# A change to a kernel

A Trainium2 kernel in raw Bass. Each change is traced through the code before it is run; then its result is given, and at the end why.

## The inputs

From the reference program:

~~~python
kernel_name = 'mk_seq_postln_d1_jaxref_r8_af30f6'
~~~

The reference program's inputs, by name, type and shape:

~~~text
L0_attn_x: float32 [2, 512, 256]
L0_attn_W_qkvz: float32 [256, 12288]
L0_attn_W_ba: float32 [256, 64]
L0_attn_conv_w: float32 [8192, 4]
L0_attn_dt_bias: float32 [32]
L0_attn_A_log: float32 [32]
L0_attn_norm_w: float32 [128]
L0_attn_W_out: float32 [4096, 256]
L0_ffn_Wr: float32 [256, 12]
L0_ffn_br: float32 [12]
L0_ffn_w1: float32 [12, 256, 640]
L0_ffn_b1: float32 [12, 640]
L0_ffn_w2: float32 [12, 640, 256]
L0_ffn_b2: float32 [12, 256]
L0_ffn_Wp1: float32 [256, 128]
L0_ffn_bp1: float32 [128]
L0_ffn_Wp2: float32 [128, 1]
L0_ffn_bp2: float32 [1]
~~~

## The kernel

This version passes the check below. Parts that the changes do not touch are left out, as marked.

~~~python
from contextlib import ExitStack
from dataclasses import dataclass
from typing import Callable
import concourse.bass as bass
from concourse import mybir
from concourse.alu_op_type import AluOpType as ALU
F32 = mybir.dt.float32
F16 = mybir.dt.float16
BF16 = mybir.dt.bfloat16
I32 = mybir.dt.int32
U32 = mybir.dt.uint32
ACT = mybir.ActivationFunctionType
AX = mybir.AxisListType.X
P = 128
B, S, H = 2, 512, 256
NK, NV, D = 16, 32, 128
R = NV // NK
HT = H // P
M = B * S // P
CH = S // P
U = M * R
TAPS = 4
EPS = 1e-6
LN_EPS = 1e-5
LEVELS = 5
GATES = 6
LNBETA, GAMMA, KAPPA, TOTAL, LOGG_HIGH, LOGG_LOW = range(GATES)
# ... lines 28 to 31 left out
SCALE = 64.0
ORDER = [
    (1, "kk", 0), (1, "load", "z"), (1, "aT", 0), (1, "kk", 1),
# ... lines 35 to 50 stand in the diff
    (1, "sq", 0), (0, "sqo", 0), (1, "p", (2, 0)), (0, "su", 2),
    (0, "pdl", 2), (1, "p", (1, 1)), (0, "sqo", 1), (1, "y", (3, 0)),
    (1, "turn", (2, 0)), (0, "oT", 1), (0, "ks", 3), (0, "qs", 3),
# ... lines 54 to 71 left out
    (0, "low", 2), (0, "low", 3), (1, "res", 2), (1, "Z", 0),
    (1, "once", 2), (1, "kd", 1), (2, "silu", 0), (1, "aL", 3),
    (0, "op", 2), (2, "decay", 1), (0, "op", 3),
# ... lines 75 to 85 stand in the diff
    ("p", (1, 1)): 6, ("y", (3, 0)): 3, ("turn", (2, 0)): 7, ("ks", 3): 2, ("qs", 3): 4,
    ("y", (2, 1)): 5, ("turn", (1, 1)): 6, ("p", (3, 0)): 7, ("p", (2, 1)): 5, ("y", (4, 0)): 6,
    ("solve", 3): 7, ("turn", (3, 0)): 3, ("decay", 0): 4, ("y", (3, 1)): 2, ("pdl", 3): 7,
# ... lines 89 to 96 left out
FIRST = [
# ... lines 98 to 102 left out
    (0, "v", (0, 1)), (0, "gl", 2), (0, "kd", 0), (0, "gl", 3),
    (0, "proj", 0), (0, "decay", 0), (0, "silu", 0), (0, "load", "out"),
    (0, "sq", 0), (0, "pT", 0), (0, "decay", 1), (1, "load", "qkv"),
# ... lines 106 to 117 stand in the diff
    (0, "turn", (1, 1)), (0, "p", (3, 0)), (0, "y", (2, 1)), (0, "y", (4, 0)),
    (0, "turn", (3, 0)), (0, "p", (2, 1)), (0, "unit", 3), (1, "gl", 0),
    (0, "turn", (2, 1)), (1, "decay", 0), (1, "tap", 1), (0, "pT", 2),
# ... lines 121 to 131 left out
    (0, "res", 3), (0, "Z", 0), (0, "once", 2), (0, "Z", 1),
    (1, "v", (1, 1)), (1, "kT", 1), (1, "silu", 0), (1, "decay", 1),
    (0, "Z", 2), (1, "kk", 0), (0, "once", 3), (1, "aT", 0),
# ... lines 135 to 148 stand in the diff
    (1, "turn", (2, 0)), (2, "gl", 0), (1, "y", (3, 0)), (1, "p", (1, 1)),
    (0, "ks", 3), (0, "qs", 3), (2, "gl", 1), (1, "p", (3, 0)),
    (0, "sqo", 2), (2, "gc", 0), (1, "y", (2, 1)), (1, "aL", 2),
# ... lines 152 to 172 left out
LAST = [
    (15, "load", "qkv"), (14, "kk", 0), (14, "gl", 3), (14, "load", "out"),
    (14, "aT", 0), (13, "Z", 2), (14, "kk", 1), (13, "split", "out"),
    (13, "once", 1), (14, "aT", 1), (13, "res", 3), (13, "solve", 0),
# ... lines 177 to 192 stand in the diff
    (14, "p", (2, 0)), (13, "su", 2), (13, "pdl", 2), (13, "sqo", 2),
    (14, "load", "z"), (14, "p", (1, 1)), (14, "y", (3, 0)), (14, "turn", (2, 0)),
    (13, "ks", 3), (13, "qs", 3), (14, "y", (2, 1)), (14, "p", (3, 0)),
# ... lines 196 to 213 left out
    (14, "turn", (4, 1)), (14, "Z", 0), (13, "low", 3), (14, "once", 2),
    (13, "op", 2), (15, "silu", 0), (15, "decay", 1), (15, "kk", 0),
    (15, "kk", 1), (14, "Z", 2), (13, "op", 3), (15, "aT", 0),
# ... lines 217 to 230 stand in the diff
    (14, "su", 2), (15, "turn", (2, 0)), (15, "p", (1, 1)), (15, "y", (3, 0)),
    (15, "unit", 0), (14, "pdl", 2), (14, "ks", 3), (15, "p", (3, 0)),
    (15, "y", (2, 1)), (15, "turn", (1, 1)), (14, "sum", 0), (14, "qs", 3),
# ... lines 234 to 273 left out
def attention(nc, ins, y_tok, const, ones, ident16, zero, bank, sb, sem, experts):
    Z0 = sb("Z0", [P, U, P], F16)
# ... lines 276 to 279 left out
    aH = sb("aH", [P, U, P], F16)
    X0 = sb("X0", [P, U, P], F16)
    aT = sb("aT", [P, 2, 4, P])
# ... lines 283 to 286 left out
    sq = sb("sq", [P, B * S])
    Y = sb("Y", [P, 2, U // 2, P // 2], F16)
    ymask = sb("ymask", [P, LEVELS, P // 2])
# ... lines 290 to 295 stand in the diff
    kkm = sb("kkm", [P, 2, 2, 2, P])
    k_tok = sb("k_tok", [P, 2, M, P])
    Z = sb("Z", [P, U, P])
# ... lines 299 to 301 left out
    pT = sb("pT", [P, 2, U, P])
# ... lines 303 to 315 left out
    out16 = sb("out16", [P, 2, R, H], F16)
    w_out = sb("w_out", [P, R, H])
    sqo = sb("sqo", [P, 2, B, R, P])
    ss = sb("ss", [P, M])
# ... lines 320 to 329 stand in the diff
    logg_half = once[:].rearrange("p g u t -> p (g u t)")
    xT = Z[:].rearrange("p u t -> p (u t)").rearrange("p (a t) -> p a t", a=HT)
    logg_all = oo[:, 0:2].rearrange("p u t -> p (u t)")
# ... lines 333 to 339 stand in the diff
    x16_high, x16_low, made, gate_step = map(sem, ("x16_high", "x16_low", "made", "gate_step"))
    qkv_high, qkv_low, z_high, z_low, out_high, out_low = map(sem, (
        "qkv_high", "qkv_low", "z_high", "z_low", "out_high", "out_low"))
    tap_in = [sem(f"tap_in{par}") for par in range(2)]
    oT_in = [sem(f"oT_in{g}") for g in range(4)]
    full = {b: sem(f"bank{b}_full") for b in range(2, 8)}
    free = {b: sem(f"bank{b}_free") for b in range(2, 8)}
    proj_full, tap0_done, tap_done, silu_done, sq_done, rs_ready = map(sem, (
# ... lines 348 to 354 stand in the diff
    kd_ready, sq_out, sum_done, rso_ready, gated, oo_high, oo_low = map(sem, (
        "kd_ready", "sq_out", "sum_done", "rso_ready", "gated", "oo_high", "oo_low"))
    def at_bank(step, x):
        return bank[:, BANK[step, x]]
    def latest(n, uses, besides):
        last = {}
# ... lines 361 to 367 left out
    def is_full(eng, n, *uses):
        for b, k in latest(n, uses, None):
            eng.wait_ge(full[b], k + 1)
    def is_free(eng, n, *uses, taking=None):
        for b, k in latest(n, uses, taking and BANK[taking]):
            eng.wait_ge(free[b], k + 1)
# ... lines 374 to 379 left out
    def filled(ins, step, x):
        ins.then_inc(full[BANK[step, x]], 1)
    def freed(ins, step, x):
        ins.then_inc(free[BANK[step, x]], 1)
    def half16(x):
        return x.bitcast(F16).rearrange("p (u t) -> p u t", u=8)
    def quads(x):
        return x.rearrange("p (a c) -> p a c", a=4)
# ... lines 388 to 395 left out
    def sync(sp):
        w_dram = ins["W_qkvz"].rearrange("(a p) (n c) -> n p a c", p=P, n=NK)
        o_dram = ins["W_out"].rearrange("(n r p) h -> n p r h", p=P, n=NK)
        def columns(b):
            return slice(b * S, (b + 1) * S)
        def load(n, par, which):
            if which == "qkv":
# ... lines 403 to 407 left out
                sp.dma_start(taps[:, par], ins["taps"][n]).then_inc(tap_in[par], 16)
# ... lines 409 to 412 left out
            else:
                if after(n, 1):
                    sp.wait_ge(out_low, n)
                sp.dma_start(w_out[:], o_dram[n]).then_inc(wo_in, 16)
# ... lines 417 to 419 left out
        def clear(i):
# ... lines 421 to 423 left out
            sp.dma_start(rows, zero[:].unsqueeze(1).broadcast_to([P, rows.shape[1], P])).then_inc(zeroed, 16)
        xT_dram = ins["xT"].rearrange("(a p) t -> p a t", p=P)
        sp.dma_start(w_ba, ins["W_ba"].rearrange("(a p) n -> p a n", p=P)).then_inc(ba_in, 16)
        sp.dma_start(xT[:, :, columns(0)], xT_dram[:, :, columns(0)]).then_inc(xT_in[0], 16)
        load(0, 0, "qkv")
        sp.dma_start(xT[:, :, columns(1)], xT_dram[:, :, columns(1)]).then_inc(xT_in[1], 16)
# ... lines 430 to 436 stand in the diff
            if n == NK - 1 and g == 0:
                is_full(sp, NK - 1, ("norm", 0), ("decay", 3), *(("v", (r, h)) for r in range(R) for h in range(2)))
                sp.wait_ge(sq_done, NK)
# ... lines 440 to 460 left out
    def tensor(pe):
        mm, turn = nc.tensor.matmul, nc.tensor.transpose
        def take(n, step, x):
            b, k = place(n, step, x)
            if after(k, 1):
                pe.wait_ge(free[b], k)
            elif b in GATE_BANKS:
                pe.wait_ge(gate_step, 16)
            return bank[:, b]
# ... lines 470 to 537 left out
        def products(n, par, g):
            is_free(pe, n, ("kT", g // 2), taking=("kk", g))
            pe.wait_ge(silu_done, 4 * n + 4)
            out = take(n, "kk", g)
            for j in range(2):
                m = 2 * g + j
                mm(out[:, j * 2 * P:j * 2 * P + P], kT[:, par, m], kT[:, par, m], start=True, stop=True)
# ... lines 545 to 568 stand in the diff
            for j in range(8):
                u = 8 * h + j
                cols = X0[:, u].rearrange("p (q w b) -> p q w b", w=2, b=b)[:, :, 0]
                last = mm(out[:, j * 64:(j + 1) * 64], aH[:, u], cols, start=True, stop=True)
# ... lines 573 to 579 stand in the diff
            filled(last, "p", lh)
        def turn_level(n, par, lh):
            l, h = lh
# ... lines 583 to 635 left out
        def ks(n, par, c):
            through_state(n, par, "ks", c, kT)
        def qs(n, par, c):
            through_state(n, par, "qs", c, qT)
        def solve(n, par, c):
# ... lines 641 to 649 left out
        def su(n, par, c):
# ... lines 651 to 664 left out
        def output(n, par, g):
# ... lines 666 to 669 left out
            for j in range(2):
                for r in range(R):
                    for i, (o, w) in enumerate(PARTS):
                        last = mm(out[:, j * H:(j + 1) * H], oT[:, g % 2, o, 2 * j + r], out16[:, w, r, :],
# ... lines 674 to 680 stand in the diff
    def scalar(act):
        do = nc.scalar.activation
        def high_x(b):
            act.wait_ge(xT_in[b], 16)
            do(x16[:, 0, :, b * S:(b + 1) * S], xT[:, :, b * S:(b + 1) * S], ACT.Copy).then_inc(x16_high, 1)
        def second_half():
            high_x(1)
        def gate_terms():
            act.wait_ge(gate_step, 5)
            do(gsc[:, 2:4], gsc[:, 2:4], ACT.Exp, scale=-1.0).then_inc(gate_step, 1)
            act.wait_ge(gate_in, 48)
# ... lines 692 to 703 left out
        def split(n, par, which):
            if which == "qkv":
# ... lines 706 to 708 left out
                do(qkv16[:, 0], w_qkv[:], ACT.Copy, scale=SCALE).then_inc(qkv_high, 1)
            elif which == "z":
                act.wait_ge(wz_in, 16 * n + 16)
                is_full(act, n, ("z", 3, 1))
                do(z16[:, 0], w_z[:], ACT.Copy, scale=SCALE).then_inc(z_high, 1)
            else:
                act.wait_ge(wo_in, 16 * n + 16)
# ... lines 716 to 722 stand in the diff
                act.wait_ge(tap_in[par], 8 * (n - par) + 16)
            if i == 0:
                is_full(act, n, ("v", (1, 0), 1), ("v", (1, 1), 1))
# ... lines 726 to 735 left out
        def silu(n, par, t):
            i = TILES.index(t)
            act.wait_ge(tap_done, 12 * n + 3 * i + 3)
            if t:
                do(con[:, i % 2], con[:, i % 2], ACT.Silu, scale=1.0 / SCALE).then_inc(silu_done, 1)
# ... lines 741 to 779 left out
            freed(last, "decay", g)
        def high_part(n, par, g):
            act.wait_ge(unit_ready, 4 * n + g + 1)
# ... lines 783 to 790 stand in the diff
            is_full(act, n, ("turn", lh))
            src = at_bank("turn", lh).rearrange("p (q b) -> p q b", b=b)
            dst = Z0[:, 8 * h:8 * h + 8].rearrange("p u t -> p (u t)")\
                .rearrange("p (q w b) -> p q w b", w=2, b=b)[:, :, 1]
            freed(do(dst, src, ACT.Copy), "turn", lh)
        def residual(n, par, g):
            is_full(act, n, ("res", g), ("Z", g, 1))
            do(res0[:, g], quads(at_bank("res", g)), ACT.Copy, scale=-1.0).then_inc(res_high, 1)
# ... lines 799 to 809 left out
        def qs(n, par, c):
# ... lines 811 to 813 left out
            for b in range(B):
                for r in range(R):
                    at = slice((b * R + r) * P, (b * R + r + 1) * P)
                    last = do(qss[:, c % 2, b, r], at_bank("qs", c)[:, at], ACT.Copy,
                              scale=gc[:, par, GAMMA, b * CH + c, r:r + 1])
            freed(last, "qs", c)
        def solve(n, par, c):
            is_full(act, n, ("solve", c), ("pdl", c - 1) if c else ("pdl", CH - 1, 1))
            freed(do(dl[:].rearrange("p b r d -> p (b r d)"), at_bank("solve", c), ACT.Copy,
                     scale=-1.0 if c else 1.0), "solve", c)
# ... lines 824 to 842 left out
        def weigh(n, par, g):
# ... lines 844 to 846 left out
            do(oo16[:, g, 0], oo[:, 4 * g:4 * g + 4], ACT.Copy).then_inc(oo_high, 1)
# ... lines 848 to 856 left out
    def vector(dve):
        tt, ts, stt = nc.vector.tensor_tensor, nc.vector.tensor_scalar, nc.vector.scalar_tensor_tensor
        nc.vector.memset(ones[:], 1.0).then_inc(made, 1)
        def low_x(b):
            dve.wait_ge(x16_high, b + 1)
            at = slice(b * S, (b + 1) * S)
            tt(x16[:, 1, :, at], xT[:, :, at], x16[:, 0, :, at], ALU.subtract).then_inc(x16_low, 1)
        def second_half():
# ... lines 865 to 877 stand in the diff
            rows = ba_v.rearrange("p (m n k) -> p m n k", m=M, n=NK)
            dve.wait_ge(gate_step, 1)
            nc.vector.tensor_copy(ba_v, bank[:, GATE_BANKS[0]]).then_inc(gate_step, 1)
            dve.wait_ge(gate_step, 2)
            ts(gsc[:, 0], rows[:, :, :, 0:R], -1.0, None, ALU.mult).then_inc(gate_step, 1)
            bias = dtA[:, 0].rearrange("p (n r) -> p n r", n=NK).unsqueeze(1).broadcast_to([P, M, NK, R])
            tt(gsc[:, 1], rows[:, :, :, R:2 * R], bias, ALU.add).then_inc(gate_step, 1)
            dve.wait_ge(gate_step, 4)
            stt(out=soft, in0=arg, scalar=-1.0, in1=arg, op0=ALU.mult, op1=ALU.max).then_inc(gate_step, 1)
            dve.wait_ge(gate_step, 8)
            stt(out=soft, in0=arg, scalar=0.0, in1=soft, op0=ALU.max, op1=ALU.add).then_inc(gate_step, 1)
            ts(dtA[:, 1], dtA[:, 1], -1.0, None, ALU.mult).then_inc(gate_step, 1)
# ... lines 890 to 895 left out
        def gate_args():
            dve.wait_ge(gate_step, 12)
            dve.wait_ge(made, 2)
            tt(kappa_arg, bank[:, GATE_BANKS[1], 256:512].rearrange("p (n u) -> p n u", n=NK),
               gates[:, :, LNBETA].rearrange("p n m r -> p n (m r)"), ALU.add).then_inc(gate_step, 1)
            logg16 = logg_half[:, 0:NK * U]
            nc.vector.tensor_copy(lower16[:], lower)
            ts(logg16, logg_all, -60000.0, None, ALU.max).then_inc(made, 1)
# ... lines 904 to 906 left out
            stt(out=gates[:, :, LOGG_LOW].rearrange("p n m r -> p n (m r)"),
                in0=logg_all.rearrange("p (n u) -> p n u", n=NK), scalar=-60000.0,
                in1=logg16.rearrange("p (n u) -> p n u", n=NK), op0=ALU.max, op1=ALU.subtract).then_inc(made, 1)
# ... lines 910 to 912 left out
        def split(n, par, which):
            if which == "qkv":
                dve.wait_ge(qkv_high, n + 1)
                stt(out=qkv16[:, 1], in0=w_qkv[:], scalar=SCALE, in1=qkv16[:, 0],
                    op0=ALU.mult, op1=ALU.subtract).then_inc(qkv_low, 1)
            elif which == "z":
                dve.wait_ge(z_high, n + 1)
                stt(out=z16[:, 1], in0=w_z[:], scalar=SCALE, in1=z16[:, 0],
                    op0=ALU.mult, op1=ALU.subtract).then_inc(z_low, 1)
            else:
# ... lines 923 to 929 stand in the diff
            dve.wait_ge(tap0_done, 4 * n + i + 1)
            for k in range(1, TAPS):
                if k > 1:
                    dve.wait_ge(tap_done, 12 * n + 3 * i + k - 1)
                out = batches(con[:, i % 2])[:, :, k:]
                stt(out=out, in0=bank[:, 0:B, 0:S - k], scalar=taps[:, par, t, TAPS - 1 - k:TAPS - k],
                    in1=out, op0=ALU.mult, op1=ALU.add).then_inc(tap_done, 1)
# ... lines 937 to 955 left out
        def products(n, par, g):
# ... lines 957 to 960 left out
            kk = at_bank("kk", g).rearrange("p (m k t) -> p m k t", m=2, k=2)
            freed(tt(kkm[:, g % 2], kk, const[:, 1:3].unsqueeze(1).broadcast_to([P, 2, 2, P]), ALU.mult), "kk", g)
        def factor(n, par, g):
            is_free(dve, n, ("kk", g), ("decay", g))
            if after(n, 1) or g >= 2:
                dve.wait_ge(aL_ready, 4 * n + g - 1)
            tt(aT[:, g % 2].rearrange("p (m r) d -> p m r d", m=2),
# ... lines 968 to 976 stand in the diff
            freed(tt(Y[:, h], at_bank("y", lh).rearrange("p (u k) -> p u k", u=8),
                     ymask[:, l].unsqueeze(1).broadcast_to([P, 8, P // 2]), ALU.mult), "y", lh)
        def p_level(n, par, lh):
# ... lines 980 to 989 left out
        def ks(n, par, c):
# ... lines 991 to 999 left out
        def su(n, par, c):
            if c == 0:
                is_full(dve, n, ("su", c), ("ks", CH - 1, 1), ("qs", CH - 1, 1))
                freed(nc.vector.tensor_copy(St[:].rearrange("p b r d -> p (b r d)"), at_bank("su", c)), "su", c)
# ... lines 1004 to 1021 left out
        def sum_squares(n, par, c):
# ... lines 1023 to 1025 left out
            nc.vector.tensor_reduce(sso[:].rearrange("p (b c r) -> p b c r", b=B, c=CH)[:, :, c], sqo[:, c % 2],
                                    AX, ALU.add).then_inc(sum_done, 1)
            if c == CH - 1:
                dve.wait_ge(sum_done, 5 * n + CH)
                s = sso[:].rearrange("p (m r) -> p m r", r=R)
                stt(out=s, in0=s, scalar=1.0 / P, in1=epsw[:, par].unsqueeze(2).broadcast_to([P, M, R]),
                    op0=ALU.mult, op1=ALU.add).then_inc(sum_done, 1)
# ... lines 1033 to 1052 left out
        run(dve, {"split": split, "tap": tap, "gc": gate_copy, "norm": norm, "tok": tok, "kk": products,
                  "aT": factor, "st": start, "y": y_level, "p": p_level, "res": residual, "ks": ks, "su": su,
                  "pdl": pdl, "sum": sum_squares, "weigh": weigh, "op": output},
            then={("split", "qkv"): second_half, ("tap", 1): gate_terms, ("tok", 1): gate_args})
# ... lines 1057 to 1070 stand in the diff
            pool.wait_ge(gc_ready, n + 1)
            is_full(pool, n, ("decay", g - 2) if g >= 2 else ("decay", g + 2, 1))
            for k, which in enumerate((LOGG_HIGH, LOGG_LOW)):
# ... lines 1074 to 1083 left out
        def unit_part(n, par, g):
            pool.wait_ge(aT_ready, 4 * n + g + 1)
            nc.gpsimd.affine_select(out=aT[:, g % 2], in_=aT[:, g % 2], pattern=[[0, 4], [1, P]], base=0,
                                    channel_multiplier=-1, compare_op=ALU.not_equal, fill=1.0)\
                .then_inc(unit_ready, 1)
        def low_part(n, par, g):
            pool.wait_ge(aH_ready, 4 * n + g + 1)
            tt(aL[:, 4 * g:4 * g + 4], aT[:, g % 2], aH[:, 4 * g:4 * g + 4], ALU.subtract).then_inc(aL_ready, 1)
# ... lines 1092 to 1101 left out
        def low_outputs(n, par, g):
            pool.wait_ge(oo_high, 4 * n + g + 1)
            tt(oo16[:, g, 1], oo[:, 4 * g:4 * g + 4], oo16[:, g, 0], ALU.subtract).then_inc(oo_low, 1)
# ... lines 1105 to 1148 left out
def feed_forward(nc, ins, y, const, ones, ident16, bank, out_dram, sb, sem):
# ... lines 1150 to 1161 left out
    before = sb("before", [P, E, E])
# ... lines 1163 to 1221 left out
    ident, strict = const[:, 0], const[:, 1]
# ... lines 1223 to 1225 left out
    zeroed = sem("zeroed")
    w_in = [sem(f"w_in{e}") for e in range(E)]
    wr_in, par_in, wp1_in, stored = map(sem, ("wr_in", "par_in", "wp1_in", "stored"))
    w_high, w_low = sem("w_high"), sem("w_low")
    norm_step, rstd_ready, y_ready, yT_full, yT_evac, y16_high, y16_low, y16_out = map(sem, (
        "norm_step", "rstd_ready", "y_ready", "yT_full", "yT_evac", "y16_high", "y16_low", "y16_out"))
    route, logits_full, chosen, placed, hot_low, hot_high, ids_full, slots = map(sem, (
        "route", "logits_full", "chosen", "placed", "hot_low", "hot_high", "ids_full", "slots"))
    chance, weight, weighed, shares_full, tile_known, bias_made = map(sem, (
        "chance", "weight", "weighed", "shares_full", "tile_known", "bias_made"))
    gate_parts, gT_full, gT_evac, b2_parts, b_full, b_evac, b1_full, b1_ready = map(sem, (
        "gate_parts", "gT_full", "gT_evac", "b2_parts", "b_full", "b_evac", "b1_full", "b1_ready"))
    gathered = [sem(f"gathered{i}") for i in range(GB)]
    turned = [sem(f"turned{i}") for i in range(XB)]
    added = [sem(f"added{i}") for i in range(2)]
    back = [sem(f"back{g}") for g in range(4)]
    h_full, h_evac, h_sum, h_high, h_low, o_full, o_evac = map(sem, (
        "h_full", "h_evac", "h_sum", "h_high", "h_low", "o_full", "o_evac"))
    consts_made, power_made, share_made = map(sem, ("consts_made", "power_made", "share_made"))
    joined, summed, mixed, first_mixed, means_made, centred = map(sem, (
        "joined", "summed", "mixed", "first_mixed", "means_made", "centred"))
    pool_full, pool_made, hidden_full, hidden_made, phi_full, phi_exp, phi_step, phi_made = map(sem, (
# ... lines 1248 to 1264 left out
        at = slice(ms.start, ms.stop)
        nc.gpsimd.tensor_tensor(rstd[:, at], rstd[:, at], power[:, at], ALU.pow).then_inc(rstd_ready, 1)
    def norm_apply(dve, i, ms, done):
        dve.wait_ge(rstd_ready, i + 1)
        for m in ms:
            nc.vector.tensor_scalar(y[:, m], y[:, m], mv[:, m, 0:1], rstd[:, m:m + 1],
                                    ALU.subtract, ALU.mult).then_inc(done, 1)
    def rows_of(g):
        return range(2 * g, 2 * g + 2)
    def load_expert(eng, e):
        eng.dma_start(raw(e), ins["w"][e]).then_inc(w_in[e], 16)
# ... lines 1276 to 1278 left out
    def load(sp):
        sp.dma_start(wr[:], ins["Wr"].rearrange("(a p) e -> p a e", p=P)).then_inc(wr_in, 16)
        sp.dma_start(br[:], ins["br"].partition_broadcast(P)).then_inc(wr_in, 16)
        sp.dma_start(index[:], ins["index"]).then_inc(wr_in, 16)
        sp.dma_start(before[:], ins["before"].partition_broadcast(P)).then_inc(wr_in, 16)
        sp.dma_start(b1p[:], ins["b1p"]).then_inc(par_in, 16)
        sp.dma_start(b1e[:], ins["b1"]).then_inc(par_in, 16)
        sp.dma_start(b2[:], ins["b2"]).then_inc(par_in, 16)
        sp.dma_start(bp1[:], ins["bp1"].rearrange("(p a) -> p a", a=1)).then_inc(par_in, 16)
# ... lines 1288 to 1306 left out
        nc.scalar.activation(part(e, w, 0), raw_part(e, w), ACT.Copy, scale=SCALE).then_inc(w_high, 1)
# ... lines 1308 to 1356 left out
        mm, turn = nc.tensor.matmul, nc.tensor.transpose
# ... lines 1358 to 1543 left out
        do = nc.scalar.activation
# ... lines 1545 to 1625 left out
    def vector(dve):
        tt, ts, stt = nc.vector.tensor_tensor, nc.vector.tensor_scalar, nc.vector.scalar_tensor_tensor
# ... lines 1628 to 1655 left out
        tt(ew[:], best[:, :, 0:TOPK], best[:, :, 0:1].broadcast_to([P, M, TOPK]), ALU.subtract).then_inc(chance, 1)
# ... lines 1657 to 1665 left out
        link(stt(out=sums[:, 0], in0=first_of[:], scalar=float(P), in1=index[:, EXTRA_SLOT], op0=ALU.mult, op1=ALU.add))
        dve.wait_ge(placed, 2)
        pos = bank[:, POS_BANK, 0:M * E].rearrange("p (m e) -> p m e", m=M)
        link(stt(out=weigh[:], in0=pos, scalar=float(P), in1=sums[:, 0].unsqueeze(1).broadcast_to([P, M, E]),
                 op0=ALU.is_ge, op1=ALU.mult))
# ... lines 1671 to 1680 left out
        tt(hi_hot, index[:, IOTA][:, 0:SPARSE].unsqueeze(1).broadcast_to([P, spots, SPARSE]),
           tile_k[:].rearrange("p k m -> p (k m)").unsqueeze(2).broadcast_to([P, spots, SPARSE]), ALU.is_equal).then_inc(hot_high, 1)
        for k in range(TOPK):
            tt(low_hot[:, k * M:(k + 1) * M], index[:, IOTA].unsqueeze(1).broadcast_to([P, M, P]),
               low_k[:, k].unsqueeze(2).broadcast_to([P, M, P]), ALU.is_equal).then_inc(hot_low, 1)
        dve.wait_ge(ids_full, 1)
        tokens = bank[:, ID_BANK, 0:SPARSE]
        ts(gidx[:], tokens, -1.0, 0.0, ALU.add, ALU.max).then_inc(slots, 1)
        link(ts(gsh[:], tokens, 0.0, index[:, SPARE], ALU.is_equal, ALU.mult))
        stt(out=sidx[:], in0=tokens, scalar=-1.0, in1=gsh[:], op0=ALU.add, op1=ALU.add).then_inc(slots, 1)
# ... lines 1691 to 1702 left out
        tt(best[:, :, 0:TOPK], ew[:], ew[:, :, 0:1].broadcast_to([P, M, TOPK]), ALU.subtract).then_inc(weight, 1)
# ... lines 1704 to 1709 left out
        red(weigh[:], prod[:].rearrange("p k m e -> p m e k"), AX, ALU.add).then_inc(weighed, 1)
# ... lines 1711 to 1718 left out
        tt(b1s[:], b1p[:], share[:].unsqueeze(2).broadcast_to([P, E, IT]), ALU.mult).then_inc(share_made, 1)
        ts(gsh[:, 0:E], share[:], 1.0 / SCALE, None, ALU.mult).then_inc(share_made, 1)
        def shares_of():
# ... lines 1722 to 1727 left out
            ts(gsh[:, E:SPARSE], gsh[:, E:SPARSE], 1.0 / SCALE, None, ALU.mult).then_inc(share_made, 1)
# ... lines 1729 to 1733 left out
        def gate_parts_of():
            dve.wait_ge(par_in, 96)
            link(tt(weigh[:], sel16[:], share[:].unsqueeze(1).broadcast_to([P, M, E]), ALU.mult))
            ts(gate16[:, 0], weigh[:], SCALE, None, ALU.mult).then_inc(gate_parts, 1)
# ... lines 1738 to 1741 left out
            stt(out=b2_16[:, 1], in0=b2[:], scalar=SCALE, in1=b2_16[:, 0], op0=ALU.mult, op1=ALU.subtract).then_inc(b2_parts, 1)
        def biases_in():
            dve.wait_ge(b1_full, 1)
            ts(b1d[:].rearrange("p t j -> p (t j)"), bank[:, ROW_BANK, 0:IT * DYN], SCALE, None, ALU.mult).then_inc(b1_ready, 1)
        def hidden(j):
            for half, (c, d) in enumerate(((0, 2 * P), (2 * P, I))):
# ... lines 1748 to 1756 left out
                stt(out=h.rearrange("p (t c) -> p t c", c=P), in0=rest[:, c // P:d // P, 1], scalar=gsh[:, j:j + 1],
                    in1=h.rearrange("p (t c) -> p t c", c=P), op0=ALU.mult, op1=ALU.add).then_inc(h_sum, 1)
            for half, (c, d) in enumerate(((0, 2 * P), (2 * P, I))):
                h = h32[:, j % 2, c:d]
                if j >= E:
                    dve.wait_ge(h_sum, 2 * (j - E) + half + 1)
                    ts(h16[:, j % 2, 0, c:d], h, 0.0, None, ALU.max).then_inc(h_high, 1)
            for half, (c, d) in enumerate(((0, 2 * P), (2 * P, I))):
                h = h32[:, j % 2, c:d]
                dve.wait_ge(h_high, 2 * j + half + 1)
                if j < E:
                    tt(h16[:, j % 2, 1, c:d], h, h16[:, j % 2, 0, c:d], ALU.subtract).then_inc(h_low, 1)
# ... lines 1769 to 1771 left out
        def scaled_rows(j):
# ... lines 1773 to 1776 left out
            red(osb[:, j % OB], out.rearrange("p (w h) -> p h w", w=2), AX, ALU.add).then_inc(o_evac, 1)
# ... lines 1778 to 1794 left out
        ts(bp2[:], bp2[:], -1.0, None, ALU.mult).then_inc(phi_step, 1)
        def join(g):
# ... lines 1797 to 1799 left out
            tt(facc[:, at], facc[:, at], gated_b2[:, at], ALU.add).then_inc(joined, 1)
# ... lines 1801 to 1805 left out
        def early_exit(b):
            f = phi[:, b:b + 1]
            dve.wait_ge(phi_exp, b + 1)
            ts(f, f, 1.0, None, ALU.add).then_inc(phi_step, 1)
# ... lines 1810 to 1812 left out
            ts(f, f, 0.7, -0.8, ALU.is_gt, ALU.mult).then_inc(phi_step, 1)
            dve.wait_ge(phi_step, 3 * b + 4)
            ts(f, f, 1.0, 1.0 / SCALE, ALU.add, ALU.mult).then_inc(phi_made, 1)
            dve.wait_ge(phi_made, b + 1)
        def mix(ms):
            for m in ms:
                stt(out=y[:, m], in0=facc[:, m], scalar=phi[:, m // CH:m // CH + 1], in1=y[:, m],
                    op0=ALU.mult, op1=ALU.add).then_inc(summed, 1)
# ... lines 1821 to 1832 left out
        ts(means[:], mv[:, 0:CH, 0], -1.0, None, ALU.mult).then_inc(means_made, 1)
# ... lines 1834 to 1840 left out
    def gpsimd(pool):
# ... lines 1842 to 1849 left out
        def scatter(j):
# ... lines 1851 to 1855 left out
            nc.gpsimd.indirect_dma_start(out=sums_dram[j % 2], out_offset=by_row(ap=sidx[:, j:j + 1].bitcast(U32), axis=0),
                                         in_=osb[:, j % OB], in_offset=None, compute_op=ALU.add).then_inc(added[j % 2], 16)
# ... lines 1858 to 1869 left out
            norm_power(pool, g + 4, rows_of(g))
    return Experts(load_early, load_next, load, load_late, high, low, normalise, sync, tensor, scalar, vector, gpsimd,
                   zeroed, clear_rows)
# ... lines 1873 to 1879 stand in the diff
        bank = ctx.enter_context(nc.psum_tensor("bank", [P, 8, 512], F32))
        def sem(name):
            return ctx.enter_context(nc.semaphore(name))
        def buffers(stack):
            return lambda name, shape, dtype=F32: stack.enter_context(nc.sbuf_tensor(name, shape, dtype))
        with ExitStack() as stack:
            experts = feed_forward(nc, ins, y, const, ones, ident16, bank, out, buffers(stack), sem)
        with ExitStack() as stack:
            sync, tensor, scalar, vector, gpsimd = attention(nc, ins, y, const, ones, ident16, zero, bank, buffers(stack), sem, experts)
# ... lines 1889 to 1906 left out
                def _(pool):
                    gpsimd(pool)
                    experts.gpsimd(pool)
# ... lines 1910 to 1916 stand in the diff
        row, col = np.indices((P, P // 2))
        ymask[:, l] = (row // (2 * b) == col // b) & (row % (2 * b) >= b)
    e, f = np.indices((E, E))
# ... lines 1920 to 1928 left out
def kernel(**inputs):
# ... lines 1930 to 1953 left out
    ins = {k: nc.dram_tensor("in_" + k, a.shape, F32, kind="ExternalInput").ap() for k, a in arrays.items()}
# ... lines 1955 to 1958 left out
~~~

## The check

Each version is built for the chip and then run in the instruction-level simulator with its race detector on. The run must end, and the outputs must be finite and agree with the reference within bounds. A version can fail by a data race, a semaphore race, a deadlock, NaN or inf, wrong values, a read of memory that it has not written, or a refusal by the build. The simulator fills memory that was never written with NaN and refuses most reads of bytes that still belong to an earlier tile.

## Change 1, to the kernel above

~~~diff
--- before.py
+++ after.py
@@ -35,16 +35,16 @@
     (1, "aT", 1), (0, "split", "z"), (0, "split", "out"), (0, "Z", 2),
     (0, "once", 1), (0, "res", 3), (1, "aH", 0), (1, "kk", 2),
     (0, "solve", 0), (1, "gl", 3), (1, "aH", 1), (1, "decay", 2),
-    (0, "Z", 1), (1, "st", 0), (0, "su", 0), (1, "st", 1),
+    (0, "Z", 1), (1, "st", 0), (0, "su", 0), (1, "st", 1), (1, "x0", 0),
     (1, "aT", 2), (0, "pdl", 0), (1, "decay", 3), (0, "ks", 1),
-    (1, "y", (0, 0)), (1, "x0", 0), (1, "kk", 3), (1, "aH", 2),
+    (1, "y", (0, 0)), (1, "kk", 3), (1, "aH", 2),
     (1, "pT", 0), (1, "aT", 3), (1, "unit", 0), (0, "solve", 1),
     (0, "once", 3), (1, "p", (0, 0)), (1, "unit", 1), (0, "qs", 1),
     (1, "st", 2), (1, "aL", 0), (0, "su", 1), (1, "pT", 1),
     (1, "aL", 1), (1, "y", (1, 0)), (0, "pdl", 1), (1, "unit", 2),
     (1, "aH", 3), (2, "load", "qkv"), (1, "turn", (0, 0)), (1, "unit", 3),
-    (1, "st", 3), (0, "Z", 3), (1, "p", (1, 0)), (1, "pT", 2),
-    (0, "ks", 2), (1, "y", (0, 1)), (2, "split", "qkv"), (1, "x0", 1),
+    (1, "st", 3), (0, "Z", 3), (1, "p", (1, 0)), (1, "x0", 1), (1, "pT", 2),
+    (0, "ks", 2), (1, "y", (0, 1)), (2, "split", "qkv"),
     (0, "qs", 2), (0, "oT", 0), (0, "solve", 2), (1, "turn", (1, 0)),
     (1, "p", (0, 1)), (0, "kd", 2), (1, "v", (1, 1)), (1, "y", (2, 0)),
     (1, "v", (1, 0)), (1, "y", (1, 1)), (1, "turn", (0, 1)), (1, "aL", 2),
@@ -75,11 +75,11 @@
 ]
 BANK = {
     ("kk", 0): 6, ("kk", 1): 4, ("Z", 2): 3, ("once", 1): 6, ("res", 3): 2,
-    ("kk", 2): 5, ("solve", 0): 4, ("decay", 2): 7, ("Z", 1): 6, ("st", 0): 2,
-    ("su", 0): 4, ("st", 1): 5, ("pdl", 0): 3, ("decay", 3): 4, ("ks", 1): 7,
+    ("kk", 2): 5, ("solve", 0): 4, ("decay", 2): 7, ("Z", 1): 6,
+    ("su", 0): 4, ("pdl", 0): 3, ("decay", 3): 4, ("ks", 1): 7,
     ("y", (0, 0)): 6, ("x0", 0): 5, ("kk", 3): 3, ("solve", 1): 4, ("once", 3): 7,
-    ("p", (0, 0)): 6, ("qs", 1): 2, ("st", 2): 5, ("su", 1): 4, ("y", (1, 0)): 3,
-    ("pdl", 1): 5, ("turn", (0, 0)): 2, ("st", 3): 4, ("Z", 3): 6, ("p", (1, 0)): 3,
+    ("p", (0, 0)): 6, ("qs", 1): 2, ("su", 1): 4, ("y", (1, 0)): 3,
+    ("pdl", 1): 5, ("turn", (0, 0)): 2, ("Z", 3): 6, ("p", (1, 0)): 3,
     ("ks", 2): 2, ("y", (0, 1)): 5, ("x0", 1): 6, ("qs", 2): 3, ("solve", 2): 4,
     ("turn", (1, 0)): 2, ("p", (0, 1)): 5, ("v", (1, 1)): 7, ("y", (2, 0)): 3, ("v", (1, 0)): 6,
     ("y", (1, 1)): 4, ("turn", (0, 1)): 5, ("p", (2, 0)): 3, ("su", 2): 2, ("pdl", 2): 4,
@@ -106,12 +106,12 @@
     (0, "tap", 0), (0, "kk", 0), (0, "aT", 0), (0, "aH", 0),
     (0, "kk", 1), (0, "aT", 1), (0, "unit", 0), (0, "aH", 1),
     (0, "kk", 2), (0, "decay", 2), (0, "st", 0), (0, "v", (1, 0)),
-    (0, "load", "z"), (0, "st", 1), (0, "kk", 3), (0, "decay", 3),
-    (0, "unit", 1), (0, "y", (0, 0)), (0, "aT", 2), (0, "x0", 0),
+    (0, "load", "z"), (0, "st", 1), (0, "x0", 0), (0, "kk", 3), (0, "decay", 3),
+    (0, "unit", 1), (0, "y", (0, 0)), (0, "aT", 2),
     (0, "aT", 3), (0, "p", (0, 0)), (0, "pT", 1), (0, "v", (1, 1)),
     (0, "aH", 2), (0, "y", (1, 0)), (0, "turn", (0, 0)), (0, "st", 2),
-    (0, "aH", 3), (0, "p", (1, 0)), (0, "st", 3), (1, "split", "qkv"),
-    (0, "x0", 1), (0, "y", (0, 1)), (0, "turn", (1, 0)), (0, "y", (2, 0)),
+    (0, "aH", 3), (0, "p", (1, 0)), (0, "st", 3), (0, "x0", 1), (1, "split", "qkv"),
+    (0, "y", (0, 1)), (0, "turn", (1, 0)), (0, "y", (2, 0)),
     (0, "p", (0, 1)), (0, "p", (2, 0)), (0, "y", (1, 1)), (0, "aL", 0),
     (0, "aL", 1), (0, "turn", (0, 1)), (0, "unit", 2), (0, "turn", (2, 0)),
     (0, "y", (3, 0)), (0, "p", (1, 1)), (1, "gc", 0), (1, "proj", 1),
@@ -135,14 +135,14 @@
     (1, "kk", 1), (1, "aT", 1), (1, "sq", 0), (1, "kk", 2),
     (0, "solve", 0), (1, "aH", 0), (0, "Z", 3), (1, "unit", 2),
     (1, "aH", 1), (0, "su", 0), (1, "decay", 2), (1, "aL", 1),
-    (1, "st", 0), (1, "kk", 3), (1, "unit", 3), (1, "st", 1),
+    (1, "st", 0), (1, "kk", 3), (1, "unit", 3), (1, "st", 1), (1, "x0", 0),
     (1, "aT", 2), (1, "decay", 3), (0, "ks", 1), (1, "pT", 2),
-    (1, "x0", 0), (1, "y", (0, 0)), (1, "aH", 2), (0, "pdl", 0),
+    (1, "y", (0, 0)), (1, "aH", 2), (0, "pdl", 0),
     (0, "solve", 1), (1, "p", (0, 0)), (0, "qs", 1), (1, "aT", 3),
     (0, "kd", 2), (1, "st", 2), (1, "aH", 3), (1, "y", (1, 0)),
     (0, "su", 1), (1, "turn", (0, 0)), (0, "pdl", 1), (1, "v", (1, 0)),
-    (1, "st", 3), (1, "p", (1, 0)), (0, "ks", 2), (0, "sqo", 0),
-    (1, "y", (0, 1)), (2, "split", "qkv"), (1, "x0", 1), (0, "qs", 2),
+    (1, "st", 3), (1, "p", (1, 0)), (1, "x0", 1), (0, "ks", 2), (0, "sqo", 0),
+    (1, "y", (0, 1)), (2, "split", "qkv"), (0, "qs", 2),
     (0, "solve", 2), (1, "p", (0, 1)), (1, "y", (2, 0)), (1, "turn", (1, 0)),
     (0, "sum", 0), (1, "turn", (0, 1)), (0, "sqo", 1), (1, "y", (1, 1)),
     (1, "p", (2, 0)), (1, "kd", 0), (0, "su", 2), (0, "pdl", 2),
@@ -177,16 +177,16 @@
     (14, "kk", 2), (13, "split", "z"), (13, "oT", 0), (14, "decay", 2),
     (14, "aH", 0), (13, "Z", 1), (14, "aH", 1), (13, "su", 0),
     (13, "pdl", 0), (14, "pT", 0), (14, "st", 0), (13, "sqo", 0),
-    (14, "st", 1), (13, "ks", 1), (14, "aT", 2), (14, "unit", 0),
-    (14, "decay", 3), (14, "x0", 0), (14, "aH", 2), (14, "unit", 1),
+    (14, "st", 1), (14, "x0", 0), (13, "ks", 1), (14, "aT", 2), (14, "unit", 0),
+    (14, "decay", 3), (14, "aH", 2), (14, "unit", 1),
     (14, "y", (0, 0)), (14, "kk", 3), (13, "sum", 0), (13, "oT", 1),
     (13, "oT", 2), (13, "solve", 1), (14, "p", (0, 0)), (13, "qs", 1),
     (14, "pT", 1), (14, "aT", 3), (14, "st", 2), (14, "aL", 0),
     (14, "unit", 2), (13, "once", 3), (14, "aL", 1), (14, "aH", 3),
     (14, "y", (1, 0)), (13, "su", 1), (14, "turn", (0, 0)), (13, "pdl", 1),
     (13, "oT", 3), (14, "unit", 3), (13, "Z", 3), (14, "pT", 2),
-    (14, "st", 3), (14, "p", (1, 0)), (13, "ks", 2), (13, "sqo", 1),
-    (14, "y", (0, 1)), (15, "split", "qkv"), (14, "x0", 1), (13, "qs", 2),
+    (14, "st", 3), (14, "p", (1, 0)), (14, "x0", 1), (13, "ks", 2), (13, "sqo", 1),
+    (14, "y", (0, 1)), (15, "split", "qkv"), (13, "qs", 2),
     (13, "kd", 2), (13, "solve", 2), (14, "p", (0, 1)), (14, "kd", 0),
     (14, "aL", 2), (14, "v", (1, 0)), (14, "y", (2, 0)), (14, "turn", (1, 0)),
     (14, "v", (1, 1)), (14, "y", (1, 1)), (14, "turn", (0, 1)), (14, "sq", 0),
@@ -217,14 +217,14 @@
     (15, "aT", 1), (14, "solve", 0), (14, "once", 1), (14, "res", 3),
     (15, "decay", 2), (15, "aH", 0), (15, "kk", 2), (14, "su", 0),
     (15, "aH", 1), (15, "kk", 3), (15, "st", 0), (14, "Z", 1),
-    (15, "st", 1), (15, "decay", 3), (15, "aT", 2), (14, "ks", 1),
+    (15, "st", 1), (15, "x0", 0), (15, "decay", 3), (15, "aT", 2), (14, "ks", 1),
     (15, "y", (0, 0)), (15, "aT", 3), (14, "split", "out"), (15, "gl", 2),
-    (15, "x0", 0), (14, "pdl", 0), (15, "aH", 2), (14, "solve", 1),
+    (14, "pdl", 0), (15, "aH", 2), (14, "solve", 1),
     (14, "qs", 1), (15, "p", (0, 0)), (15, "aH", 3), (14, "once", 3),
     (15, "st", 2), (14, "su", 1), (15, "y", (1, 0)), (15, "turn", (0, 0)),
     (14, "pT", 3), (14, "pdl", 1), (14, "Z", 3), (15, "gl", 3),
-    (14, "sqo", 0), (15, "st", 3), (14, "sqo", 1), (15, "p", (1, 0)),
-    (14, "ks", 2), (15, "y", (0, 1)), (14, "split", "z"), (15, "x0", 1),
+    (14, "sqo", 0), (15, "st", 3), (14, "sqo", 1), (15, "p", (1, 0)), (15, "x0", 1),
+    (14, "ks", 2), (15, "y", (0, 1)), (14, "split", "z"),
     (15, "oT", 1), (14, "qs", 2), (14, "solve", 2), (15, "p", (0, 1)),
     (15, "turn", (1, 0)), (15, "y", (2, 0)), (15, "pT", 0), (15, "pT", 1),
     (15, "v", (1, 1)), (15, "y", (1, 1)), (15, "turn", (0, 1)), (15, "p", (2, 0)),
@@ -290,6 +290,7 @@
     unit_cols = sb("unit_cols", [P, LEVELS, P // 2], F16)
     minus16 = sb("minus16", [P, P], F16)
     lower16 = sb("lower16", [P, P], F16)
+    pairs = sb("pairs", [P, P], F16)
     taps = sb("taps", [P, 2, 4, TAPS])
     dtA = sb("dtA", [P, 2, NV])
     decay = sb("decay", [P, 2, 2, R, P])
@@ -320,10 +321,10 @@
     rs = sb("rs", [P, M])
     epsw = sb("epsw", [P, 2, M])
     half = sb("half", [P, U])
-    floor = sb("floor", [P, M])
+    columns = sb("columns", [P, 2])
     sso = sb("sso", [P, U])
     rso = sb("rso", [P, U])
-    normw = sb("normw", [P, 1])
+    floor, normw = columns[:, 0:1], columns[:, 1:2]
     acc = y_tok
     oT = sqo[:].rearrange("p s b r d -> p s (b r d)").bitcast(F16).rearrange("p s (k u d) -> p s k u d", k=2, u=4)
     w_ba = rh[:].rearrange("p b r d -> p (b r d)")[:, 0:HT * 2 * NV].rearrange("p (a n) -> p a n", a=HT)
@@ -333,7 +334,7 @@
     kappa_arg = oo[:, 2:4].rearrange("p u t -> p (u t)").rearrange("p (n u) -> p n u", n=NK)
     ba_v = dl[:].rearrange("p b r d -> p (b r d)")
     gsc = qss[:].rearrange("p s b r d -> p (s b r d)").rearrange("p (i m n r) -> p i m n r", i=4, m=M, n=NK)
-    ident, strict, upper, lower, pairs = (const[:, i] for i in range(5))
+    ident, strict, upper, lower = (const[:, i] for i in range(4))
     ba_in, const_in, mask_in, gate_in, acc_in, wq_in, wz_in, wo_in = map(sem, (
         "ba_in", "const_in", "mask_in", "gate_in", "acc_in", "wq_in", "wz_in", "wo_in"))
     xT_in = [sem(f"xT_in{b}") for b in range(B)]
@@ -348,7 +349,7 @@
         "proj_full", "tap0_done", "tap_done", "silu_done", "sq_done", "rs_ready"))
     scaled, cleared = sem("scaled"), sem("cleared")
     zeroed, clear_rows = experts.zeroed, experts.clear_rows
-    unit_ready = sem("unit_ready")
+    unit_ready, z0_ready = sem("unit_ready"), sem("z0_ready")
     ss_ready, rs_sum = sem("ss_ready"), sem("rs_sum")
     gc_ready, gl_ready, p_ready, aT_ready, aH_ready, aL_ready, res_high = map(sem, (
         "gc_ready", "gl_ready", "p_ready", "aT_ready", "aH_ready", "aL_ready", "res_high"))
@@ -430,7 +431,7 @@
         sp.dma_start(const[:], ins["const"]).then_inc(const_in, 16)
         sp.dma_start(dtA[:, 0], ins["dt_bias"].partition_broadcast(P)).then_inc(gate_in, 16)
         sp.dma_start(dtA[:, 1], ins["A_log"].partition_broadcast(P)).then_inc(gate_in, 16)
-        sp.dma_start(normw[:], ins["norm_w"].rearrange("(p a) -> p a", a=1)).then_inc(gate_in, 16)
+        sp.dma_start(normw, ins["norm_w"].rearrange("(p a) -> p a", a=1)).then_inc(gate_in, 16)
         sp.dma_start(ymask[:], ins["ymask"]).then_inc(mask_in, 16)
         sp.dma_start(acc[:], ins["x"].rearrange("b (m p) h -> p (b m) h", p=P)).then_inc(acc_in, 16)
         def tail(n, par, g):
@@ -545,24 +546,17 @@
                 last = mm(out[:, j * 2 * P + P:(j + 1) * 2 * P], kT[:, par, m], qT[:, par, m],
                           start=True, stop=True)
             filled(last, "kk", g)
-        def start(n, par, g):
-            pe.wait_ge(aH_ready, 4 * n + g + 1)
-            out = take(n, "st", g)
-            for j in range(4):
-                at = slice(j * P, (j + 1) * P)
-                last = mm(out[:, at], aH[:, 4 * g + j], ident16[:], start=True, stop=True)
-            filled(last, "st", g)
         def turn_start(n, par, h):
-            is_free(pe, n, ("st", 2 * h), ("st", 2 * h + 1), taking=("x0", h))
+            pe.wait_ge(z0_ready, 4 * n + 2 * h + 2)
             out = half16(take(n, "x0", h))
             for j in range(8):
-                last = turn(out[:, j], X0[:, 8 * h + j], ident16[:])
+                last = turn(out[:, j], Z0[:, 8 * h + j], ident16[:])
             filled(last, "x0", h)
         def y_level(n, par, lh):
             l, h = lh
             b = 2 ** (l + 1)
             if l == 0:
-                is_free(pe, n, ("st", 2 * h), ("st", 2 * h + 1), taking=("y", lh))
+                is_free(pe, n, ("x0", h), taking=("y", lh))
             else:
                 is_free(pe, n, ("p", (l - 1, h)), taking=("y", lh))
             out = take(n, "y", lh)
@@ -573,7 +567,7 @@
             filled(last, "y", lh)
         def p_level(n, par, lh):
             l, h = lh
-            is_free(pe, n, ("y", lh), ("turn", (l - 1, h)) if l else ("x0", h), taking=("p", lh))
+            is_free(pe, n, ("y", lh), *([("turn", (l - 1, h))] if l else []), taking=("p", lh))
             out = take(n, "p", lh)
             for j in range(8):
                 last = mm(out[:, j * 64:(j + 1) * 64], Z0[:, 8 * h + j], Y[:, h, j], start=True, stop=True)
@@ -674,7 +668,7 @@
                                   start=(r == i == 0), stop=(r == R - 1 and i == len(PARTS) - 1))
             filled(last, "op", g)
         run(pe, {"proj": proj, "norm": norm, "tok": tok, "v": turn_v, "kT": turn_k, "decay": decay_sum,
-                 "kk": products, "st": start, "x0": turn_start, "y": y_level, "p": p_level, "turn": turn_level,
+                 "kk": products, "x0": turn_start, "y": y_level, "p": p_level, "turn": turn_level,
                  "res": residual, "once": apply_once, "Z": finish_z, "z": z, "ks": ks, "qs": qs,
                  "solve": solve, "su": su, "pdl": pdl, "op": output},
             then={("proj", 1): gate_rest, ("proj", 2): gate_sums})
@@ -716,7 +710,7 @@
                 if n == 0:
                     act.wait_ge(scaled, 1)
                 is_full(act, n, ("op", 3, 1))
-                do(out16[:, 0], w_out[:], ACT.Copy, scale=normw[:, 0:1]).then_inc(out_high, 1)
+                do(out16[:, 0], w_out[:], ACT.Copy, scale=normw).then_inc(out_high, 1)
         def proj(n, par, t):
             i = TILES.index(t)
             if i == 0:
@@ -783,8 +777,8 @@
             is_full(act, n, ("res", g, 1))
             do(aH[:, 4 * g:4 * g + 4], aT[:, g % 2], ACT.Copy).then_inc(aH_ready, 1)
         def turn_start(n, par, h):
-            is_full(act, n, ("x0", h), ("Z", 2 * h, 1), ("Z", 2 * h + 1, 1))
-            freed(do(Z0[:, 8 * h:8 * h + 8], half16(at_bank("x0", h)), ACT.Copy), "x0", h)
+            is_full(act, n, ("x0", h), ("res", 2 * h, 1), ("res", 2 * h + 1, 1), ("turn", (LEVELS - 1, h), 1))
+            freed(do(X0[:, 8 * h:8 * h + 8], half16(at_bank("x0", h)), ACT.Copy), "x0", h)
         def turn_level(n, par, lh):
             l, h = lh
             b = 2 ** (l + 1)
@@ -865,13 +859,17 @@
             low_x(1)
             dve.wait_ge(const_in, 16)
             nc.vector.tensor_copy(ident16[:], ident)
+            unit = ident.rearrange("p (q w) -> p q w", w=2)
+            by_two = pairs[:].rearrange("p (q w) -> p q w", w=2)
+            nc.vector.tensor_copy(by_two[:, :, 0], unit[:, :, 0])
+            tt(by_two[:, :, 1], unit[:, :, 1], unit[:, :, 0], ALU.subtract)
             ts(minus16[:], ident, -1.0, None, ALU.mult)
             for l in range(LEVELS):
                 b = 2 ** (l + 1)
                 nc.vector.tensor_copy(unit_cols[:, l].rearrange("p (q b) -> p q b", b=b),
                                       ident.rearrange("p (q w b) -> p q w b", w=2, b=b)[:, :, 1])
             dve.wait_ge(gate_in, 48)
-            ts(normw[:], normw[:], SCALE, None, ALU.mult).then_inc(scaled, 1)
+            ts(normw, normw, SCALE, None, ALU.mult).then_inc(scaled, 1)
         both = gsc.rearrange("p i m n r -> p (i m n r)")
         arg, soft = both[:, 0:512], both[:, 512:1024]
         def gate_terms():
@@ -923,7 +921,7 @@
                 dve.wait_ge(out_high, n + 1)
                 if n == 0:
                     dve.wait_ge(scaled, 1)
-                stt(out=out16[:, 1], in0=w_out[:], scalar=normw[:, 0:1], in1=out16[:, 0],
+                stt(out=out16[:, 1], in0=w_out[:], scalar=normw, in1=out16[:, 0],
                     op0=ALU.mult, op1=ALU.subtract).then_inc(out_low, 1)
         def tap(n, par, t):
             i = TILES.index(t)
@@ -968,9 +966,10 @@
                kkm[:, g % 2, :, 0].unsqueeze(2).broadcast_to([P, 2, R, P]), decay[:, g % 2], ALU.mult)\
                 .then_inc(aT_ready, 1)
         def start(n, par, g):
-            is_full(dve, n, ("st", g), ("res", g, 1), ("turn", (LEVELS - 1, g // 2), 1))
-            freed(tt(X0[:, 4 * g:4 * g + 4], quads(at_bank("st", g)),
-                     pairs.unsqueeze(1).broadcast_to([P, 4, P]), ALU.mult), "st", g)
+            dve.wait_ge(aH_ready, 4 * n + g + 1)
+            is_full(dve, n, ("Z", g, 1))
+            tt(Z0[:, 4 * g:4 * g + 4], aH[:, 4 * g:4 * g + 4], pairs[:].unsqueeze(1).broadcast_to([P, 4, P]), ALU.mult)\
+                .then_inc(z0_ready, 1)
         def y_level(n, par, lh):
             l, h = lh
             is_full(dve, n, ("y", lh))
@@ -1057,14 +1056,14 @@
     def gpsimd(pool):
         tt = nc.gpsimd.tensor_tensor
         nc.gpsimd.memset(zero[:], 0.0).then_inc(cleared, 1)
-        nc.gpsimd.memset(floor[:], P * EPS)
+        nc.gpsimd.memset(floor, P * EPS)
         nc.gpsimd.memset(half[:], -0.5).then_inc(rso_ready, 1)
         pool.wait_ge(rso_ready, 1)
         pool.wait_ge(const_in, 16)
         def norm(n, par, t):
             pool.wait_ge(ss_ready, n + 1)
             is_free(pool, n, ("tok", 0, 1), ("tok", 1, 1))
-            tt(rs[:], ss[:], floor[:], ALU.add).then_inc(rs_sum, 1)
+            tt(rs[:], ss[:], floor.broadcast_to([P, M]), ALU.add).then_inc(rs_sum, 1)
             pool.wait_ge(rs_sum, n + 1)
             tt(rs[:], rs[:], half[:, 0:M], ALU.pow).then_inc(rs_ready, 1)
         def decay_operand(n, par, g):
@@ -1873,7 +1872,7 @@
 def program(nc, ins, out):
     with ExitStack() as ctx:
         y = ctx.enter_context(nc.sbuf_tensor("y", [P, M, H], F32))
-        const = ctx.enter_context(nc.sbuf_tensor("const_sb", [P, 5, P], F32))
+        const = ctx.enter_context(nc.sbuf_tensor("const_sb", [P, 4, P], F32))
         ones = ctx.enter_context(nc.sbuf_tensor("ones", [P, P], F32))
         ident16 = ctx.enter_context(nc.sbuf_tensor("ident16", [P, P], F16))
         zero = ctx.enter_context(nc.sbuf_tensor("zero", [P, P], F32))
@@ -1910,7 +1909,7 @@
 def constants():
     import numpy as np
     i, j = np.indices((P, P))
-    const = np.stack([i == j, i < j, i <= j, i > j, (i == j) - ((i % 2 == 1) & (j == i - 1)).astype(np.float32)], 1)
+    const = np.stack([i == j, i < j, i <= j, i > j], 1)
     ymask = np.zeros((P, LEVELS, P // 2), np.float32)
     for l in range(LEVELS):
         b = 2 ** (l + 1)
~~~

### Trace

1. Hunks in order.
 - ORDER, FIRST, LAST: `("x0", 0)` moves to just after `("st", 1)`; `("x0", 1)` moves to after `("p", (1, 0))` or `("st", 3)`. The `st` steps stay in the lists.
 - BANK: `("st", 0..3)` (banks 2, 5, 5, 4) leave.
 - SBUF: `pairs` [P,128] F16 is new; `floor` and `normw` become columns of `columns` [P,2]; `const` goes from 5 to 4 planes.
 - Semaphores: `z0_ready` is new.
 - Sync: the `normw` DMA writes an AP.
 - Tensor: `start` is removed; `turn_start` reads Z0 after `z0_ready`; the y and p waits change.
 - Scalar: `turn_start` writes X0 and not Z0; the `normw` operand changes.
 - Vector: `pairs` is built; `start` writes Z0 from aH.
 - Gpsimd: `floor` memset and broadcast.
 - Host: `const` has four planes.

2. Is the algebra kept? Before, PE formed aH^T, DVE multiplied it by (i==j) minus (i odd and j==i-1) into X0, and Z0 was the transpose of X0. So Z0[i,j] was aH[i,j] times (i==j) minus (j odd and i==j-1). The new mask has even columns `unit[:, :, 0]` and odd columns `unit[:, :, 1] - unit[:, :, 0]`. Column 1 is ident column 1 minus ident column 0: row 0 gives -1, row 1 gives +1. Column 127 gives row 126 -1, row 127 +1. This matches. X0 is now `turn(out[:, j], Z0[:, 8 * h + j], ident16[:])`, the transpose. Factors of 0 and ±1 on F16 are exact, so the values are the old ones.

3. Who writes `pairs` before `start` reads it? Two DVE instructions in `second_half`, after `dve.wait_ge(const_in, 16)`, neither with an increment. The Trainium skill's VectorE page warns that a same-engine read after a write is not safe with nothing between. Here `start` waits `aH_ready >= 4n+g+1`. For n=0, g=0 that needs ACT's aH copy, which waits `unit_ready`, which waits `aT_ready`, incremented by DVE's `factor`, issued after the mask. A DVE increment later than both writes therefore stands behind the wait. The two mask writes hit disjoint columns and read only `const`. Operands are SBUF from partition 0, so no quadrant mismatch arises.

4. `z0_ready` counts. DVE increments once per g: after head n groups 0 and 1 it is 4n+2, after 2 and 3 it is 4n+4. PE waits `4 * n + 2 * h + 2`: n=0 gives 2 and 4, n=7 gives 30 and 32, n=15 gives 62 and 64. Only DVE increments it, and the printed lists keep st 0, 1 before x0 0 and st 2, 3 before x0 1.

5. Does DVE overwrite Z0 while the earlier head still reads it? `is_full(dve, n, ("Z", g, 1))` waits for PE's Z g of head n-1, whose slice is group g. The y, p and turn steps of that head, and its res g, stand before its Z g on PE, and matmuls complete in program order. The old Z0 writer waited on Z 2h and 2h+1 for a half; the new wait is per group for exactly that group. Lines of `apply_once` and `finish_z` are left out; the visible lists put once 1 before Z 1 and once 3 before Z 3. ACT's evacuation of Z takes its stream from PSUM, and an activation adds no second tensor, so an ACT read of Z0 there is implausible.

6. Does that wait deadlock? In ORDER `(1, "st", 3)` stands before `(0, "Z", 3)`, so DVE now blocks on a PE step listed later. PE's Z 3 takes bank 6, last held by `("p", (0, 0))`, freed by DVE earlier in the list. `(0, "once", 3)` and `(0, "res", 3)` are also earlier. Nothing between st 3 and Z 3 asks DVE for work, so PE reaches Z 3 and DVE resumes. Other cases: ORDER has Z 1 and Z 2 before st 0; FIRST has `(0, "Z", 3)` before `(1, "st", 0)`; LAST has `(13, "Z", 1)` before `(14, "st", 0)`, `(14, "Z", 1)` before `(15, "st", 1)`, and Z 3 before st 3 both times. No cycle.

7. aH before st: ORDER aH 0, aH 1 then st 0, st 1; aH 3 then st 3. FIRST and both LAST stretches agree, including `(15, "aH", 3)` before `(15, "st", 2)`.

8. X0 is now written by ACT. Its waits are `("res", 2h, 1)`, `("res", 2h+1, 1)`, `("turn", (4, h), 1)`: the same uses the old DVE writer waited on, over both groups. DVE's p_level writes of the earlier head come before PE's turn (4,h), so they are covered. Forward, y (0,h) now waits `is_free(pe, n, ("x0", h))`. Banks: x0 0 is 5 and y (0,0) is 6; x0 1 is 6 and y (0,1) is 5; neither wait is dropped as the taken bank.

9. p (0,h) lost its x0 wait. It reads Z0 and Y. Z0 was covered on PE by the `z0_ready` wait in `turn_start`, earlier in the queue. DVE's later X0 update follows p full, which follows y, which waited for ACT's X0 write. ACT's turn (0,h) write to Z0 follows PE's transpose reads through bank full. All three orders hold.

10. The removed PE wait on `aH_ready`: y reads aH, and `z0_ready` implies it, since DVE waited first. Rewriting aH in head n+1 waits `("res", g, 1)`, and PE passed `z0_ready` before that res, so DVE's read is over.

11. Bank order after the moves. Bank 5: kk 2, x0 0, y (0,1) or pdl 1 in list order, each freed by a listed evacuation. Bank 6: p (0,0), Z 3, x0 1, v (1,0). x0 0 jumps over steps on banks 3, 4, 7 only, x0 1 over 2 and 5, 3. ACT's early block on x0 0 needs only st 0 and st 1, so it cannot wait on itself. Transpose output remains F16 from F16 input, 8*128*2 = 2048 bytes, one bank.

12. Small columns. `floor` and `normw` occupy distinct 4-byte words, written by Pool and by DMA; no byte is shared. `floor.broadcast_to([P, M])` repeats one column with all eight values equal as before. `def columns(b)` in `sync` is local and hides nothing used there. SBUF: -512 for the const plane, +256 for `pairs`; use falls.

13. Host: the stack is now all booleans, where the old subtraction made it float. The device tensor is F32. The conversion is in left-out lines 1920 to 1953; the old cast was required anyway, since numpy refuses subtraction of booleans, so it says nothing against a later cast. Used planes 0 to 3 exist. Remaining references to `("st", ...)` in left-out lines cannot be seen; none is printed.

14. Weighing: no fault closes against the printed code. The riskiest new access is DVE's write of Z0 while head n-1 finishes, closed by `is_full(dve, n, ("Z", g, 1))`; next is the wait on a later-listed Z 3, which PE can reach. Residual doubt lies in the boolean `const` and left-out readers. The forecast is a pass.

Verdict before the run: it passes the check (chance of passing: 86 in 100).

### Result

The version passed the check.

## Why change 1 passed

A near version deadlocked:

~~~text
DeadlockException: Deadlock detected!
simulate(): machine quiescent with 18 timeline(s) still parked — deadlock:
  core 0 I-19773: parked on SemWait { wait: SyncWait { sync_type: semaphore, id: 221, ant_name: Some("bank6_full"), wait_mode: sem_ge_imm, wait_value: Some(33), wait_reg: None }, receive_overhead_ns: 4 }
  core 0 I-2263: parked on SemWait { wait: SyncWait { sync_type: semaphore, id: 238, ant_name: Some("z0_ready"), wait_mode: sem_ge_imm, wait_value: Some(12), wait_reg: None }, receive_overhead_ns: 12 }
[cut]
~~~

From that version to this one:

~~~diff
--- before.py
+++ after.py
@@ -44,5 +44,5 @@
     (1, "aL", 1), (1, "y", (1, 0)), (0, "pdl", 1), (1, "unit", 2),
     (1, "aH", 3), (2, "load", "qkv"), (1, "turn", (0, 0)), (1, "unit", 3),
-    (1, "st", 3), (1, "x0", 1), (0, "Z", 3), (1, "p", (1, 0)), (1, "pT", 2),
+    (1, "st", 3), (0, "Z", 3), (1, "p", (1, 0)), (1, "x0", 1), (1, "pT", 2),
     (0, "ks", 2), (1, "y", (0, 1)), (2, "split", "qkv"),
     (0, "qs", 2), (0, "oT", 0), (0, "solve", 2), (1, "turn", (1, 0)),
@@ -142,5 +142,5 @@
     (0, "kd", 2), (1, "st", 2), (1, "aH", 3), (1, "y", (1, 0)),
     (0, "su", 1), (1, "turn", (0, 0)), (0, "pdl", 1), (1, "v", (1, 0)),
-    (1, "st", 3), (1, "x0", 1), (1, "p", (1, 0)), (0, "ks", 2), (0, "sqo", 0),
+    (1, "st", 3), (1, "p", (1, 0)), (1, "x0", 1), (0, "ks", 2), (0, "sqo", 0),
     (1, "y", (0, 1)), (2, "split", "qkv"), (0, "qs", 2),
     (0, "solve", 2), (1, "p", (0, 1)), (1, "y", (2, 0)), (1, "turn", (1, 0)),
@@ -186,5 +186,5 @@
     (14, "y", (1, 0)), (13, "su", 1), (14, "turn", (0, 0)), (13, "pdl", 1),
     (13, "oT", 3), (14, "unit", 3), (13, "Z", 3), (14, "pT", 2),
-    (14, "st", 3), (14, "x0", 1), (14, "p", (1, 0)), (13, "ks", 2), (13, "sqo", 1),
+    (14, "st", 3), (14, "p", (1, 0)), (14, "x0", 1), (13, "ks", 2), (13, "sqo", 1),
     (14, "y", (0, 1)), (15, "split", "qkv"), (13, "qs", 2),
     (13, "kd", 2), (13, "solve", 2), (14, "p", (0, 1)), (14, "kd", 0),
@@ -224,5 +224,5 @@
     (15, "st", 2), (14, "su", 1), (15, "y", (1, 0)), (15, "turn", (0, 0)),
     (14, "pT", 3), (14, "pdl", 1), (14, "Z", 3), (15, "gl", 3),
-    (14, "sqo", 0), (15, "st", 3), (15, "x0", 1), (14, "sqo", 1), (15, "p", (1, 0)),
+    (14, "sqo", 0), (15, "st", 3), (14, "sqo", 1), (15, "p", (1, 0)), (15, "x0", 1),
     (14, "ks", 2), (15, "y", (0, 1)), (14, "split", "z"),
     (15, "oT", 1), (14, "qs", 2), (14, "solve", 2), (15, "p", (0, 1)),
~~~

The tightest place is the new cross-head wait. DVE's `start` for group 3 waits on `is_full(dve, n, ("Z", g, 1))`, the previous head's Z 3. PE's `turn_start` waits on `pe.wait_ge(z0_ready, 4 * n + 2 * h + 2)`.

In ORDER, `(1, "st", 3)` is listed before `(0, "Z", 3)`. DVE therefore blocks until PE issues that Z 3, so PE must not first wait for st 3. The passing ORDER reads `(1, "st", 3), (0, "Z", 3), (1, "p", (1, 0)), (1, "x0", 1)`, and PE reaches Z 3 first.

The near version had `(1, "st", 3), (1, "x0", 1), (0, "Z", 3)`. Its `z0_ready` wait of 12 is 4·2 + 2·1 + 2, which is `turn_start` at head 2, half 1. The twelfth increment is head 2's st 3, which needs head 1's Z 3, and that stood behind the parked PE step. `("Z", 3)` uses bank 6, so the wait for `bank6_full` 33 may be DVE's; `("x0", 1)` uses bank 6 too, so it may also be ACT's. The message names neither engine.

The other three reordered places already had the previous head's Z 3 before st 3 and could not close this cycle. The rule comes from the code: in-order lists plus these two waits. The message confirms that the machine stopped.

On a chip. No chip run of this version is shown, and a pass in the simulator leaves that open.

The trace in hindsight. The forecast was right. Step 6 decided it: it saw DVE block on a Z 3 listed later and found nothing in between that needs DVE. That is the condition the near version broke, though the step never named x0 1.

Step 11 is false in three places. "x0 0 jumps over steps on banks 3, 4, 7 only": it also passes `("y", (0, 0))` on bank 6. "over 2 and 5, 3": x0 1 passes ks 2 (bank 2) and y (0, 1) (bank 5); qs 2 on bank 3 follows it in both orders. "needs only st 0 and st 1": ACT also waits for earlier res 0, res 1 and turn (4, 0), and PE for bank 5.

Steps 5 and 8 leaned on left-out code for Z's evacuation and `p_level`; step 13 left the boolean `const` open. The pass settles these for the simulator.

To carry over. When a change makes one engine wait on a step of the previous head, check in every schedule list that the engine issuing that step has no earlier-listed step waiting on a result that the blocked engine gives only at or after its blocked step.
